# A change to a kernel

A Trainium2 kernel in Tile for eight cores. Each change is traced through the code before it is run; then its result is given, and at the end why.

## The inputs

From the reference program:

~~~python
kernel_name = 'mk_cond_resid_d2_seqx_r2_f8fc12'
~~~

The reference program's inputs, by name, type and shape, before any split over the cores:

~~~text
x: bfloat16 [4, 1024, 512]
cond_2048: bfloat16 [4, 1024]
L0_cond_W_in: bfloat16 [2048, 512]
L0_cond_W_conv: bfloat16 [1024, 1, 4]
L0_cond_b_conv: bfloat16 [1024]
L0_cond_ln_g: bfloat16 [1024]
L0_cond_ln_b: bfloat16 [1024]
L0_cond_W_xproj: bfloat16 [48, 1024]
L0_cond_W_dt: bfloat16 [16, 16]
L0_cond_b_dt: bfloat16 [16]
L0_cond_A_log: bfloat16 [16]
L0_cond_D: bfloat16 [1024]
L0_cond_W_out: bfloat16 [512, 1024]
L1_cond_q_weight: bfloat16 [512, 512]
L1_cond_k_weight: bfloat16 [512, 512]
L1_cond_v_weight: bfloat16 [512, 512]
L1_cond_w_weight: bfloat16 [512, 512]
L1_cond_u_weight: bfloat16 [512, 512]
~~~

## The kernel

This version passes the check below. Parts that the changes do not touch are left out, as marked.

~~~python
from concourse import mybir, bass
from concourse.libnrt import PhysicalAddress
from concourse.kernels.custom_comms.subchip_allgather import plan
from concourse.kernels.custom_comms.operand import DstId, remote_transfer
dt = mybir.dt
A = mybir.AluOpType
AF = mybir.ActivationFunctionType
BF, FH, F32 = dt.bfloat16, dt.float16, dt.float32
NCH = 8
def input_shard_spec():
    ba = ("core_a", "core_b")
    return {
        "x": (ba, None, None),
        "cond_2048": (ba, None),
        "L0_cond_W_conv": ("hbm", None, None),
        "L0_cond_b_conv": ("hbm",),
        "L0_cond_ln_g": ("hbm",),
        "L0_cond_ln_b": ("hbm",),
# ... lines 19 to 25 stand in the diff
        pa = PhysicalAddress.from_phys(w.dst)
        cc.remote_dma_fused([
            remote_transfer(
# ... lines 29 to 35 stand in the diff
def kernel(tc, ins, outs):
    nc = tc.nc
    V, S, G, T, Y = nc.vector, nc.scalar, nc.gpsimd, nc.tensor, nc.sync
    x, cond = ins["x"], ins["cond_2048"]
    W_in = ins["L0_cond_W_in"]
    pid = nc.partition_id()
    par = pid % 2
    sc_dram = nc.dram_tensor("lim_scratch", [NCH, 2, 16, 128], FH)
    gath = [nc.dram_tensor(f"gath{j}", [8 * 128 * 512], BF) for j in range(4)]
    import contextlib
    with contextlib.ExitStack() as st:
        ec = st.enter_context
        cst = ec(tc.sbuf_pool(name="cst", bufs=1))
        natp = ec(tc.sbuf_pool(name="natp", bufs=3))
        wk2 = ec(tc.sbuf_pool(name="wk2", bufs=2))
        wk3 = ec(tc.sbuf_pool(name="wk3", bufs=3))
# ... lines 52 to 62 stand in the diff
        tri = cst.tile([128, 128], BF, name="tri")
        onesb = cst.tile([128, 128], BF, name="onesb")
        G.memset(idf[:], 1.0)
        G.affine_select(out=idf[:], in_=idf[:], compare_op=A.is_equal, fill=0.0, base=0, pattern=[[-1, 128]], channel_multiplier=1)
        V.tensor_copy(idb[:], idf[:])
        G.memset(onesb[:], 1.0)
        G.affine_select(out=tri[:], in_=onesb[:], compare_op=A.is_ge, fill=0.0, base=0, pattern=[[1, 128]], channel_multiplier=-1)
        idh = cst.tile([128, 128], FH, name="idh")
        V.tensor_copy(idh[:], idf[:])
        zer = cst.tile([64, 128], F32, name="zer")
        V.memset(zer[:], 0.0)
        lneg = cst.tile([128, 128], FH, name="lneg")
        lpos = cst.tile([128, 128], FH, name="lpos")
        V.memset(lneg[:], -1.0)
        V.memset(lpos[:], 2.0)
        phalf = cst.tile([128, 32], F32, name="phalf")
# ... lines 79 to 85 stand in the diff
        for q in range(2):
            n = natp.tile([128, 4, 512], BF, tag="nat", name="win_nat")
            Y.dma_start(out=n[:], in_=W_in[bass.ds(q * 1024 + par * 512, 512), :].rearrange("(m p) k -> p m k", p=128))
            win_nat.append(n)
        rows = cst.tile([24, 128], BF, name="rows")
        Y.dma_start(out=rows[0:4, :], in_=cond[0, bass.ds(par * 512, 512)].rearrange("(m p) -> m p", p=128))
        Y.dma_start(out=rows[4:8, :], in_=ins["L0_cond_b_conv"].rearrange("(m p) -> m p", p=128))
        Y.dma_start(out=rows[8:12, :], in_=ins["L0_cond_ln_g"].rearrange("(m p) -> m p", p=128))
        Y.dma_start(out=rows[12:16, :], in_=ins["L0_cond_ln_b"].rearrange("(m p) -> m p", p=128))
        Y.dma_start(out=rows[16:20, :], in_=cond[0, 512:1024].rearrange("(m p) -> m p", p=128))
        Y.dma_start(out=rows[20:24, :], in_=cond[0, 0:512].rearrange("(m p) -> m p", p=128))
        wcv_b = cst.tile([128, 4, 4], BF, name="wcv_b")
        Y.dma_start(out=wcv_b[:], in_=ins["L0_cond_W_conv"].rearrange("(m p) o j -> p m (o j)", p=128))
        wx_nat = cst.tile([48, 512], BF, name="wx_nat")
        Y.dma_start(out=wx_nat[:], in_=ins["L0_cond_W_xproj"][:, :])
        wxd_nat = cst.tile([16, 512], BF, name="wxd_nat")
        Y.dma_start(out=wxd_nat[:], in_=ins["L0_cond_W_xproj"][32:48, :])
        wdt_nat = cst.tile([16, 16], BF, name="wdt_nat")
        Y.dma_start(out=wdt_nat[:], in_=ins["L0_cond_W_dt"][:, :])
        gbb = cst.tile([64, 512], BF, name="gbb")
        V.memset(gbb[:], 0.0)
        D_bc = cst.tile([128, 512], BF, name="D_bc")
        for r in range(2):
            Y.dma_start(out=gbb[32 * r:32 * r + 1, :], in_=ins["L0_cond_ln_g"][:].unsqueeze(0))
            Y.dma_start(out=gbb[32 * r + 1:32 * r + 2, :], in_=ins["L0_cond_ln_b"][:].unsqueeze(0))
        al_bc = cst.tile([128, 16], BF, name="al_bc")
# ... lines 112 to 119 stand in the diff
        ps = mm_ps("cols_ps", BF, 1024)
        T.transpose(ps[:, 0:24], rows[:], idb[0:24, 0:24])
        cols = cst.tile([128, 24], F32, name="cols")
        V.tensor_copy(cols[:], ps[:, 0:24])
        te, bc, gc, bcol, s2c, s1c = (cols[:, 4 * i:4 * i + 4] for i in range(6))
        s1sq = cst.tile([128, 4], BF, name="s1sq")
        V.tensor_tensor(s1sq[:], s1c, s1c, A.mult)
        wcv = cst.tile([128, 4, 4], F32, name="wcv")
        V.tensor_copy(wcv[:], wcv_b[:])
        diag = cst.tile([128, 4, 4, 128], BF, name="diag")
        for m in range(4):
            for j in range(4):
                G.tensor_scalar(diag[:, m, j], idb[:], wcv[:, m, j:j + 1], None, A.mult)
        dg = cst.tile([128, 4, 128], BF, name="dg")
        for m in range(4):
            V.tensor_scalar(dg[:, m], idb[:], gc[:, m:m + 1], None, A.mult)
# ... lines 136 to 140 left out
        for q in range(2):
            for k in range(4):
                ps = mm_ps("wT", BF, 1024)
                for m in range(4):
                    T.transpose(ps[:, m * 128:m * 128 + 128], win_nat[q][:, m, k * 128:k * 128 + 128], idb[:])
                (V.tensor_copy if k % 2 else S.copy)(winT[:, k, q * 512:q * 512 + 512], ps[:, 0:512])
        wdtT_ps = mm_ps("wdtT", BF, 1024)
        T.transpose(wdtT_ps[0:16, 0:16], wdt_nat[:], idb[0:16, 0:16])
# ... lines 149 to 151 left out
        ps = mm_ps("wxT_ps", BF, 1024)
        for m in range(4):
            T.transpose(ps[:, m * 32:m * 32 + 32], wx_nat[0:32, m * 128:m * 128 + 128], idb[0:32, 0:32])
        V.tensor_copy(wxT[:, :, 0:32], ps[:, 0:128].rearrange("p (m j) -> p m j", m=4))
        ps = mm_ps("wxd_ps")
# ... lines 157 to 171 left out
        est0 = wk2.tile([128, 206], F32, tag="est0", name="est0")
        ps = mm_ps("csum")
        for m in range(4):
            T.matmul(ps[:, 0:100], onesb[:], WW[:, m], start=(m == 0), stop=(m == 3))
        V.tensor_copy(est0[:, 106:206], ps[:, 0:100])
        Anc = cst.tile([128, 16], F32, name="Anc")
        cs = cst.tile([128, 100], F32, name="cs")
        xr_prev = [None]
        chunk = [dict() for _ in range(NCH)]
# ... lines 181 to 186 stand in the diff
                for c in range(2):
                    T.transpose(ps[:, k * 256 + c * 128:k * 256 + c * 128 + 128], x_sb[j][:, c, k * 128:k * 128 + 128], idb[:])
            S.copy(xT[:], ps[:].rearrange("p (k t) -> p k t", k=4))
            xr = wk2.tile([128, 4, 259], BF, tag="xr", name="xr")
            if j == 0:
                V.memset(xr[:, :, 0:3], 0.0)
            else:
                G.tensor_copy(xr[:, :, 0:3], xr_prev[0][:, :, 256:259])
            xr_prev[0] = xr
            yield
            for m in range(4):
                ps = mm_ps("xr_ps")
                for k in range(4):
                    T.matmul(ps[:, 0:256], winT[:, k, m * 128:m * 128 + 128], xT[:, k], start=(k == 0), stop=(k == 3))
                S.activation(xr[:, m, 3:259], ps[:, 0:256], AF.Identity, bias=te[:, m:m + 1])
                yield
            xc = wk2.tile([128, 4, 256], BF, tag="xc", name="xc")
            for m in range(4):
                ps = mm_ps("cv_ps")
                for jj in range(4):
                    T.matmul(ps[:, 0:256], diag[:, m, jj], xr[:, m, jj:jj + 256], start=(jj == 0), stop=(jj == 3))
                S.activation(xc[:, m], ps[:, 0:256], AF.Silu, bias=bc[:, m:m + 1])
# ... lines 209 to 211 left out
            S.activation(sq[:], xc[:], AF.Square)
            yield
            es = est0 if j == 0 else wk2.tile([128, 106], F32, tag="est", name="est")
            for c in range(2):
                ps = mm_ps("st_ps")
                for m in range(4):
                    T.matmul(ps[:, 0:51], xc[:, m, c * 128:c * 128 + 128], WW[:, m, 0:51], start=(m == 0), stop=(m == 3))
                for m in range(4):
                    T.matmul(ps[:, 51:53], sq[:, m, c * 128:c * 128 + 128], Wsq[:, m], start=(m == 0), stop=(m == 3))
# ... lines 221 to 227 stand in the diff
                if m == 1:
                    cc.wait_inc(sem_st[j], 8, acquire=[est_r[j][:]])
                ps = mm_ps("g_ps")
                for k in range(4):
                    T.matmul(ps[:, 0:256], winT[:, k, 512 + m * 128:512 + m * 128 + 128], xT[:, k], start=(k == 0), stop=(k == 3))
                S.activation(sg[:, m], ps[:, 0:256], AF.Silu)
                yield
            B["sg"] = sg
        def stage_a2(j):
            B = blk[j]
            er = est_r[j]
            if j == 0:
                G.tensor_tensor(cs[:], er[:, 106:206], B["es"][:, 106:206], A.add)
                G.tensor_tensor(cs[:, 83:99], cs[:, 83:99], bdt_bc[:], A.add)
                S.activation(Anc[:], al_bc[:], AF.Tanh)
                G.tensor_scalar(Anc[:], Anc[:], -0.01, None, A.mult)
            E = V if j == 0 else G
            stt = wk2.tile([128, 2, 53], F32, tag="stt", name="stt")
            E.tensor_tensor(stt[:].rearrange("p c k -> p (c k)"), er[:, 0:106], B["es"][:, 0:106], A.add)
            w = wk2.tile([128, 12, 2], F32, tag="stw", name="stw")
            mu, var, rstd, n2, t1, t2, nm = (w[:, i] for i in range(7))
            pre = wk2.tile([128, 4, 2, 32], F32, tag="pre", name="pre")
            G.memset(pre[:], 1.0)
            E.tensor_scalar(mu, stt[:, :, 48], 1.0 / 1024, None, A.mult)
            E.tensor_tensor(t1, mu, mu, A.mult)
            E.tensor_scalar(var, stt[:, :, 51], 1.0 / 1024, 1e-5, A.mult, A.add)
            E.tensor_tensor(var, var, t1, A.subtract)
            E.tensor_scalar(var, var, 1e-5, None, A.max)
            G.tensor_tensor(rstd, var, nhalf[:, 0:2], A.pow)
# ... lines 257 to 260 left out
            E.tensor_tensor(t2, t2, stt[:, :, 52], A.add)
            E.tensor_tensor(t1, mu, stt[:, :, 49], A.mult)
            E.tensor_scalar(t1, t1, -2.0, None, A.mult)
            E.tensor_tensor(t2, t2, t1, A.add)
# ... lines 265 to 268 left out
            E.tensor_tensor(t2, t2, t1, A.add)
            E.tensor_tensor(t2, t2, rstd, A.mult)
            E.tensor_scalar(t2, t2, cs[:, 99:100], None, A.add)
            E.tensor_scalar(t2, t2, 0.0, 1.0, A.max, A.min)
            G.tensor_tensor(nm, t2, phalf[:, 0:2], A.pow)
            yield
            for c in range(2):
# ... lines 276 to 281 left out
                E.tensor_tensor(p0, p0, cb3, A.add)
# ... lines 283 to 285 left out
            S.activation(pre[:, 2], pre[:, 2], AF.Tanh)
            for c in range(2):
                E.tensor_tensor(pre[:, 2, c, 0:16], pre[:, 2, c, 0:16], Anc[:], A.mult)
            E.tensor_scalar(pre[:, 2], pre[:, 2], 1.0, None, A.add)
            yield
            yield
            ps = mm_ps("prT_ps")
            for i in range(4):
                T.transpose(ps[0:64, i * 128:i * 128 + 128], pre[:, i].rearrange("p c d -> p (c d)"), idf[:])
            rw = wk2.tile([48, 128], FH, tag="rw", name="rw")
            bca = wk2.tile([48, 3, 128], F32, tag="bca", name="bca")
            S.copy(bca[:], ps[0:48, 0:384].rearrange("p (i t) -> p i t", i=3))
            S.copy(rw[:], ps[0:48, 384:512])
            bT, cT, aT = (bca[:, i] for i in range(3))
            yield
            Pp = wk2.tile([48, 128], F32, tag="Pp", name="Pp")
            rP = wk2.tile([48, 128], F32, tag="rP", name="rP")
            V.tensor_tensor_scan(Pp[:], aT, zer[0:48, :], 1.0, A.mult, A.add)
            V.reciprocal(rP[:], Pp[:])
            bdP = wk2.tile([48, 128], F32, tag="bdP", name="bdP")
            V.tensor_tensor(bdP[:], bT, rP[:], A.mult)
            pk = wk2.tile([48, 2, 128], FH, tag="pk", name="pk")
            V.tensor_scalar(pk[:, 0], rP[:], 10.0, None, A.mult)
            V.tensor_tensor(pk[:, 1], cT, Pp[:], A.mult)
            bdb = wk2.tile([48, 128], FH, tag="bdb", name="bdb")
            G.tensor_copy(bdb[:], bdP[:])
            for c in range(2):
                Y.dma_start(out=sc_dram[2 * j + c].rearrange("k d t -> d k t"), in_=pk[32 * c:32 * c + 16])
            pe = wk2.tile([48, 48], F32, tag="pe", name="pe")
            G.tensor_scalar(pe[:], idf[0:48, 0:48], Pp[:, 127:128], None, A.mult)
            yield
            ps2 = mm_ps("bd_ps")
            T.transpose(ps2[:, 0:48], bdP[:], idf[0:48, 0:48])
            T.matmul(ps2[:, 64:112], onesf[0:48, :], pe[:], start=True, stop=True)
            nbd = wk2.tile([128, 48], F32, tag="nbd", name="nbd")
            S.mul(nbd[:], ps2[:, 0:48], -1.0)
            Pe = wk2.tile([128, 48], F32, tag="Pe", name="Pe")
            S.copy(Pe[:], ps2[:, 64:112])
            for c in range(2):
                C = chunk[2 * j + c]
                C["Pe"], C["nbd"] = Pe[:, 32 * c:32 * c + 16], nbd[:, 32 * c:32 * c + 16]
                C["bdb"], C["cP"], C["rw"], C["rstd"] = bdb[32 * c:32 * c + 16], pk[32 * c:32 * c + 16, 1], rw[32 * c:32 * c + 2], rstd[:, c:c + 1]
            yield
        def stage_a3(ci):
            C, c = chunk[ci], ci % 2
            xc = blk[ci // 2]["xc"]
            LR = wk2.tile([128, 512], FH, tag="LR", name="LR")
            for q in range(4):
                Y.dma_start(out=LR[32 * q:32 * q + 1, :], in_=sc_dram[ci, 0:1, 4 * q:4 * q + 4].rearrange("k d t -> k (d t)"))
            C["LR"] = LR
            Tc = wk2.tile([128, 16, 128], FH, tag="Tc", name="Tc")
            for h in range(2):
                E = V if ci == 0 and h else G
                E.tensor_tensor(Tc[:, h * 8:h * 8 + 8], tri[:].unsqueeze(1).to_broadcast([128, 8, 128]), C["nbd"][:, h * 8:h * 8 + 8].unsqueeze(2).to_broadcast([128, 8, 128]), A.mult)
            C["T"] = Tc
            yield
            ps = mm_ps("xn_ps")
            for m in range(4):
                T.matmul(ps[:, m * 128:m * 128 + 128], xc[:, m, c * 128:c * 128 + 128], dg[:, m], start=(m == 0), stop=False, skip_group_check=True)
            T.matmul(ps[:], C["rw"], gb[32 * c:32 * c + 2, :], start=False, stop=True, skip_group_check=True)
            xn = wk3.tile([128, 512], FH, tag="xn", name="xn")
            S.activation(xn[:], ps[:], AF.Copy, scale=C["rstd"])
            C["xn"] = xn
            yield
            ps2 = mm_ps("M_ps")
            T.matmul(ps2[:, 0:128], C["bdb"], C["cP"], start=True, stop=True)
            MT = wk3.tile([128, 128], FH, tag="MT", name="MT")
            S.copy(MT[:], ps2[:, 0:128])
            G.tensor_tensor(MT[:], MT[:], tri[:], A.mult)
            C["MT"] = MT
            xnD = wk3.tile([128, 512], FH, tag="xnD", name="xnD")
            G.tensor_tensor(xnD[:], xn[:], D_bc[:], A.mult)
            C["xnD"] = xnD
            yield
            Cb = wk2.tile([128, 16, 128], FH, tag="Cb", name="Cb")
            Y.dma_start(out=Cb[:], in_=sc_dram[ci, 1].partition_broadcast(128))
            C["Cb"] = Cb
# ... lines 363 to 366 left out
        U = [dict() for _ in range(64)]
        grp = [dict() for _ in range(16)]
        def unit(u):
            return u // 8, (u // 4) % 2, (u // 2) % 2, u % 2
        def scan_prep(u):
            ci, g, hh, dh = unit(u)
            C, R = chunk[ci], grp[u // 4]
            if u % 4 == 0:
                R["lo"] = wk2.tile([128, 2, 16, 128], FH, tag="lo", name="lo")
                R["kk"] = wk2.tile([128, 2, 16, 128], FH, tag="kk", name="kk")
            ht = g * 2 + hh
            ps = psv.tile([128, 1024], F32, tag="pv", name="pv")
# ... lines 379 to 389 stand in the diff
            for q in range(2):
                r = 32 * (dh * 2 + q)
                T.matmul(ps[:, q * 512:q * 512 + 512], lpos[r:r + 1, :], chunk[ci]["LR"][r:r + 1, :], start=False, stop=True, skip_group_check=True, tile_position=(r, 0))
        def scan_e(u):
            ci, g, hh, dh = unit(u)
            e = grp[u // 4]["lo"][:, hh, dh * 8:dh * 8 + 8, 0]
            V.scalar_tensor_tensor(e, qs[g][:, hh, dh * 8:dh * 8 + 8], -10.0, e, A.add, A.max)
        def scan_h0(u):
            ci, g, hh, dh = unit(u)
            e = grp[u // 4]["lo"][:, hh, dh * 8:dh * 8 + 8, 0]
            h0 = U[u]["ps"][:].rearrange("p (d t) -> p d t", d=8)[:, :, 0]
            V.tensor_tensor(h0, e, h0, A.min)
        def scan_run(u):
            ci, g, hh, dh = unit(u)
            R = grp[u // 4]
            V.tensor_tensor_scan(R["kk"][:, hh, dh * 8:dh * 8 + 8].rearrange("p d t -> p (d t)"), R["lo"][:, hh, dh * 8:dh * 8 + 8].rearrange("p d t -> p (d t)"), U[u]["ps"][:], 0.0, A.max, A.min)
        def grp_state(n, hh):
            ci, g = n // 2, n % 2
            R = grp[n]
            G.tensor_tensor(qs[g][:, hh], R["kk"][:, hh, :, 127], R["lo"][:, hh, :, 127], A.subtract)
            G.tensor_tensor(qs[g][:, hh], qs[g][:, hh], chunk[ci]["Pe"], A.mult)
        def grp_ck(n, hh, E):
            kk = grp[n]["kk"]
            E.tensor_tensor(kk[:, hh], kk[:, hh], chunk[n // 2]["Cb"][:], A.mult)
        def grp_sum(n, half):
            ci, g = n // 2, n % 2
            R, C = grp[n], chunk[ci]
            if half == 0:
                R["y"] = mm_ps("yps", F32, 512)
            yo = R["y"][:, 0:256].rearrange("p (h t) -> p h t", h=2)
            if half:
                for hh in range(2):
                    hs = slice((g * 2 + hh) * 128, (g * 2 + hh) * 128 + 128)
                    T.matmul(yo[:, hh], C["xn"][:, hs], C["MT"][:], start=False, stop=False, skip_group_check=True)
                    T.matmul(yo[:, hh], C["xnD"][:, hs], idh[:], start=False, stop=False, skip_group_check=True)
# ... lines 425 to 442 stand in the diff
            for k in range(n):
                ps = mm_ps("wT", BF, 1024)
                for m in range(4):
                    T.transpose(ps[:, m * 128:m * 128 + 128], nat[:, m, k * 128:k * 128 + 128], idb[:])
                (V.tensor_copy if k % 2 and E is V else S.copy)(dst[:, k], ps[:, 0:512])
                yield
        def l1_weights():
            W_out = ins["L0_cond_W_out"]
            for hf in range(2):
                n = natp.tile([128, 4, 512], BF, tag="nat", name="wo_nat")
                Y.dma_start(out=n[:], in_=W_out[:, bass.ds(par * 512 if hf == 0 else 512 - par * 512, 512)].rearrange("(m p) k -> p m k", p=128))
                yield from transpose_w(woT[:, hf * 4:hf * 4 + 4], n, 4, V)
            yield from kqv_weights()
        def kqv_weights():
            for nm in "kvq":
                i = "kquvw".index(nm)
                n = natp.tile([128, 4, 512], BF, tag="nat", name=f"nat_{nm}")
                Y.dma_start(out=n[:], in_=ins[f"L1_cond_{nm}_weight"].rearrange("(m p) k -> p m k", p=128))
                WT[nm] = cst.tile([128, 4, 512], BF, name=f"W{nm}T")[:]
                yield from transpose_w(WT[nm], n, 4, S)
                ws = natp.tile([128, 4, 512], BF, tag="nat", name="ws")
                for h in range(2):
                    S.activation(ws[:, 2 * h:2 * h + 2], WT[nm][:, 2 * h:2 * h + 2], AF.Square)
                    yield
                ps = mm_ps("ss_ps")
# ... lines 468 to 470 left out
                S.copy(ss[:, i], ps[:, 0:4])
# ... lines 472 to 474 left out
        def demod(nm, i):
            G.tensor_scalar(ss[:, i], ss[:, i], 1e-8, None, A.add)
            G.tensor_tensor(dc[:, i], ss[:, i], nhalf[:, 0:4], A.pow)
            if nm == "q":
                G.tensor_tensor(dc[:, i], dc[:, i], dc[:, 0], A.mult)
                G.tensor_scalar(dc[:, i], dc[:, i], 32.0 ** -0.5, None, A.mult)
            if nm == "v":
                G.tensor_tensor(dc[:, i], dc[:, i], s2c, A.mult)
        ss = cst.tile([128, 5, 4], F32, name="ss")
        dc = cst.tile([128, 5, 4], F32, name="dc")
        def late_weights():
            late = cst.tile([128, 2, 4, 512], BF, tag="winT", name="late")
            WT["w"], WT["vu"] = late[:, 0], late[:, 1]
            yield from weights("wuV", G)
        def weights(names, E):
            for nm in names:
                if nm == "V":
                    n = natp.tile([128, 4, 512], BF, tag="nat", name="nat_V")
                    Y.dma_start(out=n[:], in_=ins["L1_cond_v_weight"].rearrange("(m p) k -> p m k", p=128))
                    yield
                    for m in range(4):
                        G.tensor_scalar(n[:, m], n[:, m], dc[:, 3, m:m + 1], None, A.mult)
                    yield
# ... lines 498 to 505 stand in the diff
                n = natp.tile([128, 4, 512], BF, tag="nat", name=f"nat_{nm}")
                Y.dma_start(out=n[:], in_=ins[f"L1_cond_{nm}_weight"].rearrange("(m p) k -> p m k", p=128))
                yield
                ws = natp.tile([128, 4, 512], BF, tag="nat", name="ws")
                si = 1 if nm in "wu" else 0
                for hm in range(2):
                    E.tensor_tensor(ws[:, 2 * hm:2 * hm + 2], n[:, 2 * hm:2 * hm + 2], s_bc[:, si].unsqueeze(1).to_broadcast([128, 2, 512]), A.mult)
                    yield
                for m in range(4):
                    S.activation(ws[:, m], ws[:, m], AF.Square, accum_out=ss[:, i, m:m + 1])
                    yield
                demod(nm, i)
                yield
                for m in range(4):
                    E.tensor_scalar(n[:, m], n[:, m], dc[:, i, m:m + 1], None, A.mult)
                yield
# ... lines 522 to 541 stand in the diff
            bs = wk2.tile([128, 6], F32, tag="bs", name="bs")
            ba = wk2.tile([128, 4], F32, tag="ba", name="ba")
            V.bn_stats(bs[:], x1s[:])
            V.bn_aggr(ba[:, 0:2], bs[:])
            yield
# ... lines 547 to 622 stand in the diff
        run(stage_a(0))
        run(stage_a2(0))
# ... lines 625 to 632 stand in the diff
            jobs.append([16 * (j - 1), 1, stage_a2(j)])
# ... lines 634 to 676 stand in the diff
~~~

## The check

Each version is built for the chip and then run in the instruction-level simulator with its race detector on. The run must end, and the outputs must be finite and agree with the reference within bounds. A version can fail by a data race, a semaphore race, a deadlock, NaN or inf, wrong values, a read of memory that it has not written, or a refusal by the build. The simulator fills memory that was never written with NaN and refuses most reads of bytes that still belong to an earlier tile. Tile gives a tile its slot at its first write; tiles of one tag take their slots in the order in which the code first writes them, while other ready work may be reordered; a deadlock over slots is found when the kernel is built.

## Change 1, to the kernel above

~~~diff
--- before.py
+++ after.py
@@ -19,7 +19,7 @@
         "L0_cond_D": ("hbm",),
         "L0_cond_W_xproj": (None, "hbm"),
     }
-def pair_send(tc, cc, sem, out, in_):
+def pair_send(tc, cc, sem, out, src):
     for arm in tc.SwitchCoreId([mybir.EngineType.Pool], n=128):
         me = plan(2, arm.node_id_4 & 1)[arm.pa.phys]
         (w,) = [w for w in me.writes if w.dst != me.phys]
@@ -29,7 +29,7 @@
                 dst_ids=[DstId(rid=pa.rid, pnc=pa.pnc)],
                 dma_engine_mask=w.engines,
                 remote_sem=sem.sem,
-                src=in_,
+                src=src(me.rank),
                 dst=out,
             )
         ])
@@ -52,11 +52,15 @@
         psv = ec(tc.psum_pool(name="psv", bufs=3))
         psm = ec(tc.psum_pool(name="psm", bufs=2))
         est_r = [cst.tile([128, 206 if j == 0 else 106], F32, name=f"est_r{j}") for j in range(4)]
-        yx = [cst.tile([128, 4, 128], BF, name=f"yx{c}") for c in range(NCH)]
-        shared = [t[:] for t in est_r] + [t[:] for t in yx] + [g[:] for g in gath]
+        yx = [cst.tile([128, 4, 128], BF, name=f"yx{c}") for c in range(4)]
+        kvx = [cst.tile([128, 2, 512], BF, name=f"kvx{c}") for c in range(4)]
+        shared = [t[:] for t in est_r] + [t[:] for t in yx] + [t[:] for t in kvx] + [g[:] for g in gath]
         cc = ec(tc.collective(replica_groups=[list(range(8))], shared_outs=shared, sems=16))
-        sem_st, sem_y, sem_o = cc.sems[0:4], cc.sems[4:12], cc.sems[12:16]
+        sem_st, sem_y, sem_kv, sem_o = (cc.sems[4 * i:4 * i + 4] for i in range(4))
+        mode = {"tail": False}
         def mm_ps(name="mm", dtype=F32, n=512):
+            if mode["tail"]:
+                return psv.tile([128, 2 * n], dtype, tag="pv", name=name)
             return psm.tile([128, n], dtype, tag="mm", name=name)
         idf = cst.tile([128, 128], F32, name="idf")
         idb = cst.tile([128, 128], BF, name="idb")
@@ -79,7 +83,8 @@
         nhalf = cst.tile([128, 32], F32, name="nhalf")
         V.memset(phalf[:], 0.5)
         V.memset(nhalf[:], -0.5)
-        x_sb = [cst.tile([128, 2, 512], BF, name=f"x_sb{j}") for j in range(4)]
+        x_sb = [wk2.tile([128, 2, 512], BF, tag="x_sb", name="x_sb")]
+        xo = [cst.tile([128, 512], BF, name=f"xo{j}") for j in range(4)]
         xv = x[0].rearrange("(j c p) f -> j p c f", p=128, c=2)
         Y.dma_start(out=x_sb[0][:], in_=xv[0])
         win_nat = []
@@ -112,8 +117,8 @@
         bdt_bc = cst.tile([128, 16], BF, name="bdt_bc")
         Y.dma_start(out=al_bc[:], in_=ins["L0_cond_A_log"][:].partition_broadcast(128))
         Y.dma_start(out=bdt_bc[:], in_=ins["L0_cond_b_dt"][:].partition_broadcast(128))
-        for j in range(1, 4):
-            Y.dma_start(out=x_sb[j][:], in_=xv[j])
+        x_sb.append(wk2.tile([128, 2, 512], BF, tag="x_sb", name="x_sb"))
+        Y.dma_start(out=x_sb[1][:], in_=xv[1])
         Y.dma_start(out=D_bc[:], in_=ins["L0_cond_D"][:].partition_broadcast(128))
         s_bc = cst.tile([128, 2, 512], BF, name="s_bc")
         Y.dma_start(out=s_bc[:], in_=cond[0].rearrange("(a k) -> a k", a=2).partition_broadcast(128))
@@ -181,6 +186,10 @@
         blk = [dict() for _ in range(4)]
         def stage_a(j):
             B = blk[j]
+            if j > 1:
+                x_sb.append(wk2.tile([128, 2, 512], BF, tag="x_sb", name="x_sb"))
+                Y.dma_start(out=x_sb[j][:], in_=xv[j])
+                yield
             xT = cst.tile([128, 4, 256], BF, tag="xT", name="xT")
             ps = mm_ps("xT_ps", BF, 1024)
             for k in range(4):
@@ -221,7 +230,7 @@
                 S.copy(es[:, c * 53:c * 53 + 53], ps[:, 0:53])
                 yield
             B["es"] = es
-            pair_send(tc, cc, sem_st[j], est_r[j][:], es[:])
+            pair_send(tc, cc, sem_st[j], est_r[j][:], lambda r: es[:])
             yield
             sg = wk3.tile([128, 4, 256], BF, tag="sg", name="sg")
             for m in range(4):
@@ -379,11 +388,17 @@
             for q in range(2):
                 d0 = dh * 8 + q * 4
                 T.matmul(ps[:, q * 512:q * 512 + 512], C["xn"][:, ht * 128:ht * 128 + 128], C["T"][:, d0:d0 + 4], start=True, stop=False)
+            U[u]["ps"] = ps
+        def scan_lo(u):
+            ci, g, hh, dh = unit(u)
+            C, R, ps = chunk[ci], grp[u // 4], U[u]["ps"]
             for q in range(2):
                 r = 32 * (dh * 2 + q)
                 T.matmul(ps[:, q * 512:q * 512 + 512], lneg[r:r + 1, :], C["LR"][r:r + 1, :], start=False, stop=True, tile_position=(r, 0))
+        def scan_evac(u):
+            ci, g, hh, dh = unit(u)
+            R, ps = grp[u // 4], U[u]["ps"]
             S.copy(R["lo"][:, hh, dh * 8:dh * 8 + 8], ps[:].rearrange("p (d t) -> p d t", d=8))
-            U[u]["ps"] = ps
         def scan_hi(u):
             ci, g, hh, dh = unit(u)
             ps = U[u]["ps"]
@@ -425,18 +440,22 @@
             for d in range(half * 8, half * 8 + 8):
                 T.matmul(yo, idh[:], R["kk"][:, :, d], start=(d == 0), stop=(d == 15), skip_group_check=True)
             if half:
-                if g == 0:
-                    C["yg"] = wk2.tile([128, 4, 128], BF, tag="yg", name="yg")
+                if n % 4 == 0:
+                    pair[n // 4]["yg"] = wk2.tile([128, 2, 4, 128], BF, tag="yg", name="yg")
                 R["ys"] = wk2.tile([128, 2, 128], FH, tag="ys", name="ys")
                 S.copy(R["ys"][:], yo)
         def grp_gate(n):
             ci, g = n // 2, n % 2
             C, tt = chunk[ci], (ci % 2) * 128
-            V.tensor_tensor(C["yg"][:, 2 * g:2 * g + 2], grp[n]["ys"][:], blk[ci // 2]["sg"][:, 2 * g:2 * g + 2, tt:tt + 128], A.mult)
-        def y_send(ci):
-            pair_send(tc, cc, sem_y[ci], yx[ci][:], chunk[ci]["yg"][:])
-        def y_wait(ci):
-            cc.wait_inc(sem_y[ci], 8, acquire=[yx[ci][:]])
+            V.tensor_tensor(pair[n // 4]["yg"][:, ci % 2, 2 * g:2 * g + 2], grp[n]["ys"][:], blk[ci // 2]["sg"][:, 2 * g:2 * g + 2, tt:tt + 128], A.mult)
+        def y_send(j):
+            yg = pair[j]["yg"]
+            pair_send(tc, cc, sem_y[j], yx[j][:], lambda r: yg[:, 1 - r])
+            yo = wk2.tile([128, 4, 128], BF, tag="yo", name="yo")
+            G.tensor_copy(yo[:], yg[:, bass.ds(par, 1)].rearrange("p o m t -> p (o m) t"))
+            pair[j]["yo"] = yo
+        def y_wait(j):
+            cc.wait_inc(sem_y[j], 8, acquire=[yx[j][:]])
         woT = cst.tile([128, 8, 512], BF, name="woT")
         WT = {}
         def transpose_w(dst, nat, n, E):
@@ -498,8 +517,8 @@
                     for ik in range(4):
                         ps = mm_ps("wvu")
                         for om in range(4):
-                            T.matmul(ps[:], n[:, om, ik * 128:ik * 128 + 128], WT["u"][:, om], start=(om == 0), stop=(om == 3))
-                        S.copy(WT["vu"][:, ik], ps[:])
+                            T.matmul(ps[:, 0:512], n[:, om, ik * 128:ik * 128 + 128], WT["u"][:, om], start=(om == 0), stop=(om == 3))
+                        S.copy(WT["vu"][:, ik], ps[:, 0:512])
                         yield
                     continue
                 i = "kquvw".index(nm)
@@ -522,20 +541,19 @@
                 if nm not in WT:
                     WT[nm] = (natp.tile([128, 4, 512], BF, tag="nat", name="WuT") if nm == "u" else cst.tile([128, 4, 512], BF, name=f"W{nm}T"))[:]
                 yield from transpose_w(WT[nm], n, 4, E)
-        KT = cst.tile([128, 4, 1024], BF, name="KT")
-        VV = cst.tile([128, 8, 512], BF, name="VV")
+        pair = [dict() for _ in range(4)]
+        kvs = [cst.tile([128, 2, 512], BF, name=f"kvs{j}") for j in range(4)]
         QT = cst.tile([128, 4, 512], BF, name="QT")
         xq = cst.tile([128, 4, 4, 128], BF, name="xq")
-        pair = [dict() for _ in range(4)]
-        def stage_c(ci):
-            j, c = ci // 2, ci % 2
-            C = chunk[ci]
-            xs = x_sb[j][:, c]
-            ps = mm_ps("op")
-            T.matmul(ps[:], idb[:], xs, start=True, stop=False)
+        def stage_c(j):
+            xs = xo[j][:]
+            Y.dma_start(out=xs, in_=x[0, bass.ds(j * 256 + par * 128, 128), :])
+            yield
+            ps = mm_ps("op")[:, 0:512]
+            T.matmul(ps, idb[:], xs, start=True, stop=False)
             for k in range(8):
-                T.matmul(ps[:], (C["yg"] if k < 4 else yx[ci])[:, k % 4], woT[:, k], start=False, stop=(k == 7))
-            S.copy(xs, ps[:])
+                T.matmul(ps, (pair[j]["yo"] if k < 4 else yx[j])[:, k % 4], woT[:, k], start=False, stop=(k == 7))
+            S.copy(xs, ps)
             yield
             x1s = wk2.tile([128, 512], BF, tag="x1s", name="x1s")
             V.tensor_tensor(x1s[:], xs, s_bc[:, 0], A.mult)
@@ -547,76 +565,125 @@
             G.tensor_scalar(ba[:, 2:3], ba[:, 1:2], 1e-5, None, A.add)
             G.tensor_tensor(ba[:, 2:3], ba[:, 2:3], nhalf[:, 0:1], A.pow)
             yield
-            yield
             V.tensor_scalar(x1s[:], x1s[:], ba[:, 0:1], ba[:, 2:3], A.subtract, A.mult)
             yield
-            if c == 0:
-                pair[j]["xhT"] = wk2.tile([128, 4, 2, 128], BF, tag="xhT", name="xhT")
-            xhT = pair[j]["xhT"]
             ps = mm_ps("xh_ps", BF, 1024)
             for k in range(4):
                 T.transpose(ps[:, k * 128:k * 128 + 128], x1s[:, k * 128:k * 128 + 128], idb[:])
-            S.copy(xhT[:, :, c], ps[:, 0:512].rearrange("p (k t) -> p k t", k=4))
-            yield
-            ps = mm_ps("k_ps")
+            S.copy(xq[:, j], ps[:, 0:512].rearrange("p (k t) -> p k t", k=4))
+            yield
+            ps = mm_ps("k_ps")[:, 0:512]
             for o in range(4):
                 for k in range(4):
-                    T.matmul(ps[:, o * 128:o * 128 + 128], WT["k"][:, k, o * 128:o * 128 + 128], xhT[:, k, c], start=(k == 0), stop=(k == 3))
-            S.copy(KT[:, :, ci * 128:ci * 128 + 128], ps[:].rearrange("p (o t) -> p o t", o=4))
-            yield
-            ps = mm_ps("v_ps")
+                    T.matmul(ps[:, o * 128:o * 128 + 128], WT["k"][:, k, o * 128:o * 128 + 128], xq[:, j, k], start=(k == 0), stop=(k == 3))
+            S.copy(kvs[j][:, 0], ps)
+            yield
+            ps = mm_ps("v_ps")[:, 0:512]
             for k in range(4):
-                T.matmul(ps[:], xhT[:, k, c], WT["v"][:, k], start=(k == 0), stop=(k == 3))
-            S.copy(VV[:, ci], ps[:])
-            yield
-            if c == 1:
-                G.tensor_copy(xq[:, j], xhT[:, :, bass.ds(par, 1), :].rearrange("p k o t -> p k (o t)"))
-                yield
-                ps = mm_ps("q_ps")
-                for o in range(4):
-                    for k in range(4):
-                        T.matmul(ps[:, o * 128:o * 128 + 128], WT["q"][:, k, o * 128:o * 128 + 128], xq[:, j, k], start=(k == 0), stop=(k == 3))
-                for o in range(4):
-                    S.mul(QT[:, o, j * 128:j * 128 + 128], ps[:, o * 128:o * 128 + 128], dc[:, 1, o:o + 1])
-                yield
-        def stage_d():
-            at = natp.tile([128, 4, 512], BF, tag="nat", name="at")
+                T.matmul(ps, xq[:, j, k], WT["v"][:, k], start=(k == 0), stop=(k == 3))
+            S.copy(kvs[j][:, 1], ps)
+            yield
+            pair_send(tc, cc, sem_kv[j], kvx[j][:], lambda r: kvs[j][:])
+            ps = mm_ps("q_ps")[:, 0:512]
+            for o in range(4):
+                for k in range(4):
+                    T.matmul(ps[:, o * 128:o * 128 + 128], WT["q"][:, k, o * 128:o * 128 + 128], xq[:, j, k], start=(k == 0), stop=(k == 3))
+            for o in range(4):
+                S.mul(QT[:, o, j * 128:j * 128 + 128], ps[:, o * 128:o * 128 + 128], dc[:, 1, o:o + 1])
+            yield
+            cc.wait_inc(sem_kv[j], 8, acquire=[kvx[j][:]])
+            yield
+        at = [None]
+        acc = [dict() for _ in range(4)]
+        tiles = [t for j in range(4) for t in (kvs[j], kvx[j])]
+        def ex_tile(i):
+            return wk2.tile([128, 1024], BF, tag="kk" if i % 2 else "lo", name="ex")
+        def unit_rows(g, hp, kt, nq, first, last):
+            st_ = {}
+            def sc():
+                st_["ps"] = ps = psv.tile([128, 1024], F32, tag="pv", name="sc")
+                for hh in range(2):
+                    h = hp * 2 + hh
+                    T.matmul(ps[:, hh * 512:hh * 512 + nq], tiles[kt][32 * h:32 * h + 32, 0, g * 128:g * 128 + 128], QT[32 * h:32 * h + 32, g, 0:nq], start=True, stop=True, tile_position=(32 * h, 0))
+            def ex():
+                st_["ex"] = e = ex_tile(hp)
+                S.activation(e[:].rearrange("p (h q) -> p h q", h=2)[:, :, 0:nq], st_["ps"][:].rearrange("p (h q) -> p h q", h=2)[:, :, 0:nq], AF.Exp)
+            def av():
+                if first:
+                    acc[g]["po"], acc[g]["pd"] = psm.tile([128, 512], F32, tag="mm", name="po"), psm.tile([128, 512], F32, tag="mm", name="pd")
+                for hh in range(2):
+                    h = hp * 2 + hh
+                    e = st_["ex"][:, hh * 512:hh * 512 + nq]
+                    s0, s1 = kt == kt0[0], kt == kt0[1]
+                    T.matmul(acc[g]["po"][32 * h:32 * h + 32, 0:nq], tiles[kt][:, 1, g * 128 + 32 * h:g * 128 + 32 * h + 32], e, start=s0, stop=s1, tile_position=(0, 32 * h))
+                    T.matmul(acc[g]["pd"][32 * h:32 * h + 32, 0:nq], onesb[:, 0:32], e, start=s0, stop=s1, tile_position=(0, 32 * h))
+            kt0 = (first_kt[0], first_kt[1])
+            return sc, ex, av
+        first_kt = [0, 5]
+        def unit_last(g, hp, kq, first):
+            st_ = {}
+            def sc():
+                st_["ps"] = ps = psv.tile([128, 1024], F32, tag="pv", name="sc")
+                for k in range(4):
+                    for hh in range(2):
+                        h = hp * 2 + hh
+                        T.matmul(ps[:, hh * 512 + k * 128:hh * 512 + k * 128 + 128], tiles[kq * 4 + k][32 * h:32 * h + 32, 0, g * 128:g * 128 + 128], QT[32 * h:32 * h + 32, g, 384:512], start=True, stop=True, tile_position=(32 * h, 0))
+            def ex():
+                st_["ex"] = e = ex_tile(hp)
+                S.activation(e[:], st_["ps"][:], AF.Exp)
+            def av():
+                if first:
+                    acc[g]["po"], acc[g]["pd"] = psm.tile([128, 512], F32, tag="mm", name="po"), psm.tile([128, 512], F32, tag="mm", name="pd")
+                for k in range(4):
+                    kt = kq * 4 + k
+                    for hh in range(2):
+                        h = hp * 2 + hh
+                        e = st_["ex"][:, hh * 512 + k * 128:hh * 512 + k * 128 + 128]
+                        T.matmul(acc[g]["po"][32 * h:32 * h + 32, 0:128], tiles[kt][:, 1, g * 128 + 32 * h:g * 128 + 32 * h + 32], e, start=(kt == 0), stop=(kt == 7), tile_position=(0, 32 * h))
+                        T.matmul(acc[g]["pd"][32 * h:32 * h + 32, 0:128], onesb[:, 0:32], e, start=(kt == 0), stop=(kt == 7), tile_position=(0, 32 * h))
+            return sc, ex, av
+        def keep(g):
+            acc[g]["s"] = t = wk2.tile([128, 2, 384], F32, tag="Cb" if g % 2 else "Tc", name="acc")
+            V.tensor_copy(t[:, 0], acc[g]["po"][:, 0:384])
+            V.tensor_copy(t[:, 1], acc[g]["pd"][:, 0:384])
+        def norm_rows(g):
+            t = acc[g]["s"]
+            V.tensor_tensor(t[:, 0], t[:, 0], acc[g]["po"][:, 0:384], A.add)
+            V.tensor_tensor(t[:, 1], t[:, 1], acc[g]["pd"][:, 0:384], A.add)
+            V.reciprocal(t[:, 1], t[:, 1])
+            V.scalar_tensor_tensor(at[0][:, g, 0:384], t[:, 0], dc[:, 3, g:g + 1], t[:, 1], A.mult, A.mult)
+        def norm_last(g):
+            t = acc[g]["s"]
+            V.reciprocal(t[:, 1, 0:128], acc[g]["pd"][:, 0:128])
+            V.scalar_tensor_tensor(at[0][:, g, 384:512], acc[g]["po"][:, 0:128], dc[:, 3, g:g + 1], t[:, 1, 0:128], A.mult, A.mult)
+        def run_units(units, between=lambda i: None):
+            n = len(units)
+            for i in range(-1, n + 1):
+                if i + 1 < n:
+                    units[i + 1][0]()
+                if 0 <= i < n:
+                    units[i][1]()
+                if i >= 1:
+                    units[i - 1][2]()
+                    if units[i - 1][3]:
+                        units[i - 1][3]()
+                    between(i - 1)
+        gath_src = [nc.dram_tensor(f"gsrc{j}", [128 * 512], BF) for j in range(4)]
+        ov = outs[0][:, :, :].rearrange("b (j p t) f -> j b p t f", j=4, p=2)
+        def final(j):
+            ps = mm_ps("fin")[:, 0:512]
             for g in range(4):
-                po = mm_ps("po")
-                pd = mm_ps("pd")
-                for kt in range(8):
-                    for hp in range(2):
-                        ps = psv.tile([128, 1024], F32, tag="pv", name="sc")
-                        for hh in range(2):
-                            h = hp * 2 + hh
-                            T.matmul(ps[:, hh * 512:hh * 512 + 512], KT[32 * h:32 * h + 32, g, kt * 128:kt * 128 + 128], QT[32 * h:32 * h + 32, g], start=True, stop=True, tile_position=(32 * h, 0))
-                        ex = wk2.tile([128, 1024], BF, tag="kk" if hp else "lo", name="ex")
-                        S.activation(ex[:], ps[:], AF.Exp)
-                        for hh in range(2):
-                            h = hp * 2 + hh
-                            e = ex[:, hh * 512:hh * 512 + 512]
-                            T.matmul(po[32 * h:32 * h + 32, :], VV[:, kt, g * 128 + 32 * h:g * 128 + 32 * h + 32], e, start=(kt == 0), stop=(kt == 7), tile_position=(0, 32 * h))
-                            T.matmul(pd[32 * h:32 * h + 32, :], onesb[:, 0:32], e, start=(kt == 0), stop=(kt == 7), tile_position=(0, 32 * h))
-                rd = wk2.tile([128, 512], F32, tag="Tc", name="rd")
-                V.reciprocal(rd[:], pd[:])
-                V.scalar_tensor_tensor(at[:, g], po[:], dc[:, 3, g:g + 1], rd[:], A.mult, A.mult)
-            ov = outs[0][:, :, :].rearrange("b (j p t) f -> j b p t f", j=4, p=2)
-            for j in range(4):
-                ps = mm_ps("fin")
-                for g in range(4):
-                    T.matmul(ps[:], at[:, g, j * 128:j * 128 + 128], WT["w"][:, g], start=(g == 0), stop=False)
-                for k in range(4):
-                    T.matmul(ps[:], xq[:, j, k], WT["vu"][:, k], start=False, stop=(k == 3))
-                ob = wk2.tile([128, 512], BF, tag="ob", name="ob")
-                V.tensor_tensor(ob[:], ps[:], x_sb[j][:, bass.ds(par, 1), :].rearrange("p o f -> p (o f)"), A.add)
-                obd = gath_src[j]
-                Y.dma_start(out=obd[:].rearrange("(p f) -> p f", p=128), in_=ob[:])
-                cc.remote_dma_broadcast_einops(gath[j][:], obd[:], remote_sem=sem_o[j], repeat="R c -> S (R c)")
-                cc.wait_inc(sem_o[j], gath_inc, acquire=[gath[j][:]])
-                for b in range(4):
-                    Y.dma_start(out=ov[j, b], in_=gath[j][b * 131072:(b + 1) * 131072].rearrange("(p t f) -> p t f", p=2, t=128))
-        gath_inc = 16
-        gath_src = [nc.dram_tensor(f"gsrc{j}", [128 * 512], BF) for j in range(4)]
+                T.matmul(ps, at[0][:, g, j * 128:j * 128 + 128], WT["w"][:, g], start=(g == 0), stop=False)
+            for k in range(4):
+                T.matmul(ps, xq[:, j, k], WT["vu"][:, k], start=False, stop=(k == 3))
+            ob = wk2.tile([128, 512], BF, tag="ob", name="ob")
+            V.tensor_tensor(ob[:], ps, xo[j][:], A.add)
+            obd = gath_src[j]
+            Y.dma_start(out=obd[:].rearrange("(p f) -> p f", p=128), in_=ob[:])
+            cc.remote_dma_broadcast_einops(gath[j][:], obd[:], remote_sem=sem_o[j], repeat="R c -> S (R c)")
+            cc.wait_inc(sem_o[j], 16, acquire=[gath[j][:]])
+            for b in range(4):
+                Y.dma_start(out=ov[j, b], in_=gath[j][b * 131072:(b + 1) * 131072].rearrange("(p t f) -> p t f", p=2, t=128))
         def run(gen):
             for _ in gen:
                 pass
@@ -625,8 +692,8 @@
         run(stage_a3(0))
         run(stage_a(1))
         jobs = []
-        for ci in range(NCH):
-            jobs.append([8 * ci + 15, 1, stage_c(ci)])
+        for j in range(4):
+            jobs.append([16 * j + 22, 1, stage_c(j)])
         for j in range(1, 4):
             if j > 1:
                 jobs.append([16 * (j - 2), 1, stage_a(j)])
@@ -634,43 +701,76 @@
         for ci in range(1, NCH):
             jobs.append([8 * (ci - 1) + 1 if ci % 2 else 8 * (ci - 1) + 2, 1, stage_a3(ci)])
         jobs.append([0, 2, l1_weights()])
-        jobs.append([42, 1, late_weights()])
+        jobs.append([36, 1, late_weights()])
         EN = mybir.EngineType
+        def slot(s):
+            if s + 2 < 64:
+                scan_prep(s + 2)
+                scan_lo(s + 2)
+            if 0 <= s + 1 < 64:
+                scan_hi(s + 1)
+            if s + 2 < 64:
+                scan_evac(s + 2)
+            if 0 <= s + 1 < 64:
+                scan_e(s + 1)
+            if 0 <= s < 64:
+                scan_run(s)
+            if 0 <= s + 1 < 64:
+                scan_h0(s + 1)
+            for n in range(16):
+                sl = 4 * n + 3
+                if s == sl - 1:
+                    grp_state(n, 0)
+                    grp_ck(n, 0, G)
+                if s == sl + 1:
+                    grp_state(n, 1)
+                if s == sl + 2:
+                    grp_ck(n, 1, V)
+                if s == sl + 3:
+                    grp_sum(n, 0)
+                if s == sl + 4:
+                    grp_sum(n, 1)
+                if s == sl + 5:
+                    grp_gate(n)
+                if n % 4 == 3 and s == sl + 6:
+                    y_send(n // 4)
+                if n % 4 == 3 and s == sl + 7:
+                    y_wait(n // 4)
+            for job in jobs:
+                if s >= job[0] and job[2] is not None:
+                    for _ in range(job[1]):
+                        if next(job[2], 1) == 1:
+                            job[2] = None
+                            break
         with tc.manual_schedule(engines={EN.PE, EN.Activation, EN.DVE, EN.Pool}):
-            for s in range(-2, 96):
-                if 0 <= s + 1 < 64:
-                    scan_hi(s + 1)
-                if s + 2 < 64:
-                    scan_prep(s + 2)
-                if 0 <= s + 1 < 64:
-                    scan_e(s + 1)
-                if 0 <= s < 64:
-                    scan_run(s)
-                if 0 <= s + 1 < 64:
-                    scan_h0(s + 1)
-                for n in range(16):
-                    sl = 4 * n + 3
-                    if s == sl - 1:
-                        grp_state(n, 0)
-                        grp_ck(n, 0, G)
-                    if s == sl + 1:
-                        grp_state(n, 1)
-                    if s == sl + 2:
-                        grp_ck(n, 1, V)
-                    if s == sl + 3:
-                        grp_sum(n, 0)
-                    if s == sl + 4:
-                        grp_sum(n, 1)
-                    if s == sl + 5:
-                        grp_gate(n)
-                    if n % 2 and s == sl + 6:
-                        y_send(n // 2)
-                    if n % 2 and s == sl + 7:
-                        y_wait(n // 2)
-                for job in jobs:
-                    if s >= job[0] and job[2] is not None:
-                        for _ in range(job[1]):
-                            if next(job[2], 1) == 1:
-                                job[2] = None
-                                break
-        stage_d()
+            for s in range(-2, 64):
+                slot(s)
+            mode["tail"] = True
+            units = []
+            for g in range(4):
+                for kt in range(6):
+                    for hp in range(2):
+                        end = kt == 5 and hp == 1
+                        units.append((*unit_rows(g, hp, kt, 384, kt == 0 and hp == 0, end), (lambda g=g: keep(g)) if end else None))
+            tail = [63]
+            def between(i):
+                tail[0] += 1
+                slot(tail[0])
+            run_units(units, between)
+            at[0] = natp.tile([128, 4, 512], BF, tag="nat", name="at")
+            first_kt[0], first_kt[1] = 6, 7
+            units = []
+            for g in range(4):
+                for kt in (6, 7):
+                    for hp in range(2):
+                        end = kt == 7 and hp == 1
+                        units.append((*unit_rows(g, hp, kt, 384, kt == 6 and hp == 0, end), (lambda g=g: norm_rows(g)) if end else None))
+            run_units(units)
+            units = []
+            for g in range(4):
+                for kq in range(2):
+                    for hp in range(2):
+                        end = kq == 1 and hp == 1
+                        units.append((*unit_last(g, hp, kq, kq == 0 and hp == 0), (lambda g=g: norm_last(g)) if end else None))
+            run_units(units, lambda i: final(i // 4) if i in (3, 7, 11) else None)
+            final(3)
~~~

### Trace

1. The hunks, in order.
- `pair_send` takes `src` as a function of `me.rank`.
- `yx` shrinks to 4 tiles and 4 `kvx` tiles join `shared`. The 16 semaphores split 4/4/4/4. `mm_ps` in tail mode draws on `psv`, tag `pv`.
- `x_sb` becomes a 2-slot `wk2` tag, `xo` is added, and `stage_a(j>1)` gains a load and a yield.
- `scan_prep` splits into `scan_prep`, `scan_lo` and `scan_evac`.
- `yg` becomes per pair, [128,2,4,128], and `yo` is added. `y_send` and `y_wait` go by pair.
- `KT` and `VV` give way to `kvs`/`kvx`, and `stage_c(j)` handles only the core's own 128 rows.
- `stage_d` becomes `unit_rows`, `unit_last`, `keep`, `norm_*` and `final`, inside the manual schedule. Job times move.

2. Which half goes where? `xo` loads rows `j * 256 + par * 128`, so a core owns chunk `par`. It sends `yg[:, 1 - r]`, the peer's chunk, into `yx[j]` and keeps `yg[:, par]` as `yo`. Shapes match: [128,4,128] on both sides. In `stage_c`, `woT[:, 0:4]` comes from columns `par*512` (own half) and 4..7 from the other, paired with `yo` and `yx`. This needs `me.rank == par`; `plan` is not printed, so nothing here contradicts it. The `kvs` send does not depend on rank.

3. Semaphores. `sem_st`, `sem_y`, `sem_kv` and `sem_o` take indices 0-3, 4-7, 8-11 and 12-15. Each element has one sender and one wait: 8 for a pair send, 16 for the broadcast, as those calls counted before. No element is shared by two transfers.

4. Does the extra yield in `stage_a` move `wait_inc(sem_st)` past `stage_a2`'s first read of `er`? For j=2, starting at s=0: load at 0, xT at 1, xr at 2-5, then xc. Lines 209-211 must hold the `sq` tile and the `xc` record, so at most one yield fits there, four trips at most: 6-9. Then sq 10, statistics 11-12, send 13, m=0 at 14, m=1 with the wait at 15. `stage_a2(2)` starts at 16, one slot after. For j=3: wait at 31, start at 32. Tight, but ordered.

5. `xT` has one slot. `stage_a(2)` reads it for m=3 at s=17; `stage_a(3)` writes the new one at s=17 also. The job list holds `stage_a(2)` first, so the read precedes the write in code. `x_sb[2]` reuses the slot of `x_sb[0]`, whose only readers are the transposes already traced. `late` takes the `winT` slot at about s=44, after `stage_a(3)`'s last `winT` read at 33.

6. Scan order. Within slot s, `pv` tiles s, s+1 and s+2 are live; tile s-1 was finished by `scan_run` in the slot before. Three fit in three. `scan_evac(s+2)` comes after `scan_lo(s+2)`, and `scan_hi(s+2)` runs only in the next slot, after the copy. At s=-2 only unit 0's preparation, lo and copy run; at 63 `scan_run(63)` closes the scans.

7. Is `QT[:, :, 0:384]` complete before the first unit reads it? `stage_c` has ten yields: load, op, statistics, pow, normalise, xh, k, v, q, wait. j=2 starts at 54: q at 62, `wait_inc(sem_kv[2])` at 63. The first `sc` comes after slot 63, so `kvs`/`kvx` 0..2 and 384 columns exist. The y wait for j=2 (n=11, sl=47) is at 54, before the op at 55. For j=3: y send 69, y wait 70, op 71, q 78, kv wait 79. The first run of 48 units carries slots 64..111, so j=3 ends inside it; kt 6 and 7 come afterwards.

8. Tail PSUM. `pv` is 4096 bytes, 2 banks; three make 6, and two `mm` make 8. A BF request [128,2048] is also 4096 bytes. `grp_sum(14)` uses `mm` at 62-63 and is copied out at 63, before `po`/`pd` take both `mm` slots. `grp_sum(15,0)` at 66 holds a `pv` across to 67. Live at the end of 66: the next unit's scores, `yps`, and a `wvu` tile whose `S.copy` is in the same slot. The next `sc` can take the `wvu` slot, then `ex` releases another before `grp_sum(15,1)`. Never more than three, if a freed slot can be reused whichever tile freed it.

9. `ex` on tags `lo`/`kk`. `ex(0)` takes the slot of group 14's `lo` (last read at 60), `ex(1)` that of `kk` 14 (last read at 63). At i=3, `ex(3)` needs a `kk`: `kk` 15 is busy until slot 67, but `av(1)` at i=2 freed `ex(1)`'s. So a slot is free; only strict rotation would make it wait for 67, and nothing printed shows rotation.

10. Accumulation. The start flag comes at kt 0 (then 6) for each head, on partitions 32h. The Trainium skill's PSUM page says a first matmul clears its bank only on the quadrants it writes, so hp=1's start leaves hp=0's sums alone. The next group's `po`/`pd` wait for `keep`, traced right after the last `av`. `keep` tiles: g=0,2 on `Tc`, g=1,3 on `Cb`, two slots each, all four live. The last `Cb` read is at 65, well before `keep(0)`.

11. In `unit_last`, four matmuls with start share a bank at disjoint columns. Each is complete alone, and clearing bits does not touch data. The two row tiles write different banks, which the PSUM page asks for. `norm_last` and `norm_rows` give each VectorE instruction at most one PSUM input.

12. `final(0..2)` run after every `norm_rows`; `final(3)` after `norm_last(3)`. `xo` then holds the post-projection residual that `x_sb` held. The Pool waits on `sem_o` follow each core's own send, in the same order on all cores.

13. Space: `x_sb`/`xo` net 0, K/V net 0, `yx` -4 KiB, `yg`/`yo`/`xhT` net 0. No growth.

14. Weighing: no certain fault follows. The riskiest new access is the first `sc` at kt 5 reading `kvx[2]`, closed by `cc.wait_inc(sem_kv[j], 8, ...)` at slot 63. What remains open is `me.rank` and slot choice in the tail. The forecast is a pass.

Verdict before the run: it passes the check (chance of passing: 73 in 100).

### Result

The version passed the check.

## Why change 1 passed

A near version deadlocked:

~~~text
concourse.bass_interp.DeadlockException: Deadlock detected!
Tile wvu_4348 (needed by I-4349, InstMatmult from kernel.py::520) is waiting for a slot of tag 'pv' of pool 'psv' (bufs=3); all of that tag's slots are held by sc_4314, sc_4330, yps_4339.
If the tiles on a line above must be live at the same time, raise bufs= for their tag or give some of them another tag.
Core 0, ins I-4350, InstMatmult from kernel.py::520 deadlocked waiting for instruction I-4349, InstMatmult from kernel.py::520 to start in instruction I-4350
Core 0, ins I-4351, InstMatmult from kernel.py::520 deadlocked waiting for instruction I-4350, InstMatmult from kernel.py::520 to start in instruction I-4351
[cut]
~~~

From that version to this one:

~~~diff
--- before.py
+++ after.py
@@ -659,13 +659,14 @@
         def run_units(units, between=lambda i: None):
             n = len(units)
-            for i in range(-2, n):
-                if i + 2 < n:
-                    units[i + 2][0]()
-                if i >= 0:
+            for i in range(-1, n + 1):
+                if i + 1 < n:
+                    units[i + 1][0]()
+                if 0 <= i < n:
                     units[i][1]()
-                    units[i][2]()
-                    if units[i][3]:
-                        units[i][3]()
-                    between(i)
+                if i >= 1:
+                    units[i - 1][2]()
+                    if units[i - 1][3]:
+                        units[i - 1][3]()
+                    between(i - 1)
         gath_src = [nc.dram_tensor(f"gsrc{j}", [128 * 512], BF) for j in range(4)]
         ov = outs[0][:, :, :].rearrange("b (j p t) f -> j b p t f", j=4, p=2)
~~~

The tightest place is tag `pv` with its three slots once `mode["tail"]` sends every `mm_ps` tile there while the score tiles `sc` use it too. `grp_sum(15, 0)` takes `yps` in one slot call and `grp_sum(15, 1)` with `S.copy(R["ys"][:], yo)` frees it only in the next, so in between just two slots are left for scores and for the jobs' tiles.

The passing `run_units` loops `for i in range(-1, n + 1)`: it issues `units[i + 1][0]()`, then `units[i][1]()`, whose `AF.Exp` reads the previous score tile, and only then `between(i - 1)`. When `between` runs, one score tile still waits for its exponent. With `yps` that makes two, and the third slot serves `wvu`; the tiles of `stage_c(3)` come only from slot 71 on, after `yps` is freed.

The near version looped from -2 and issued `units[i + 2][0]()`, so at `between(i)` two score tiles had no exponent issued yet. Its message shows the sum: `wvu_4348` waits while the slots are held by `sc_4314`, `sc_4330`, `yps_4339`. The exponents that would free the scores come later in Activation's manual order than the `S.copy` of `wvu`, which waits for `wvu`'s matmuls, hence the deadlock. The rule comes from the message and the code.

On a chip. No chip run of this version is shown, and a pass in the simulator leaves that open.

The trace in hindsight. The forecast was right. Step 8 decided it: `pv` has three slots and holds one pending score tile, `yps` and one job tile at slot 66. It leaves the order of `ex` before `between` implicit, but its count is right; one more pending score tile gives the near version's message.

Step 6 holds: `scan_run(s-1)`, issued in slot s-1, frees the tile slot that `scan_prep(s+2)` takes in slot s. Step 3's "one sender" is false for `sem_o`: each of the eight cores' broadcasts adds 2 to a receiver's element, which makes the 16. Step 12's "Pool waits on `sem_o`" is false too: `cc.wait_inc` as called here executes nothing and holds no engine, and this core's later accesses to `gath[j]` wait for the count.

Step 4 rested on left-out lines for the yield count, and step 2 on the unprinted `plan` for `me.rank == par`; the pass settles both for the simulated run. Step 9's doubt about strict rotation is settled too: the build found no deadlock.

To carry over. When score tiles issued ahead share a PSUM tag with job tiles under a manual schedule, count at each call between units the tiles whose releasing read is issued later, add any tile held across calls, and leave a slot for the next one.
